# A change to a kernel

A Trainium2 kernel in raw Bass. Each change is traced through the code before it is run; then its result is given, and at the end why.

## The inputs

From the reference program:

~~~python
kernel_name = 'mk_pixart_resid_d1_seqx_r2_48d257'
~~~

The reference program's inputs, by name, type and shape:

~~~text
x: float32 [8, 512, 512]
ctx_1024: float32 [8, 512, 512]
cond_1024: float32 [8, 512]
L0_xcond_fusion_W: float32 [512, 1024]
L0_xcond_fusion_b: float32 [512]
L0_xcond_ln_gamma: float32 [512]
L0_xcond_ln_beta: float32 [512]
L0_ffn_W_fc: float32 [2048, 512]
L0_ffn_ln_w: float32 [2048]
L0_ffn_ln_b: float32 [2048]
L0_ffn_W_proj: float32 [512, 2048]
~~~

## The kernel

This version passes the check below. Parts that the changes do not touch are left out, as marked.

~~~python
from contextlib import ExitStack
import concourse.bass as bass
from concourse import mybir
F32 = mybir.dt.float32
F32R = mybir.dt.float32r
BF16 = mybir.dt.bfloat16
F16 = mybir.dt.float16
ALU = mybir.AluOpType
ACT = mybir.ActivationFunctionType
AX_X = mybir.AxisListType.X
RADD = bass.bass_isa.ReduceOp.add
NB = 8
S = 512
HID = 2048
L = 4
KC = 4
# ... lines 17 to 30 left out
JOBS = [
    (0, 0, 0), (1, 0, 0), (0, 0, 1), (0, 1, 1), (1, 0, 1), (0, 0, 2), (0, 1, 2),
    (1, 1, 1), (0, 0, 3), (0, 1, 3), (1, 1, 2), (1, 0, 2), (2, 0, 0), (1, 1, 3),
    (1, 0, 3), (2, 0, 1), (2, 1, 1), (3, 0, 0), (2, 0, 2), (2, 1, 2), (3, 0, 1),
    (3, 1, 1), (2, 1, 3), (2, 0, 3), (3, 1, 2), (3, 0, 2), (4, 0, 0), (3, 1, 3),
    (3, 0, 3), (4, 0, 1), (4, 1, 1), (5, 0, 0), (4, 0, 2), (4, 1, 2), (5, 0, 1),
    (5, 1, 1), (4, 0, 3), (4, 1, 3), (5, 0, 2), (5, 1, 2), (6, 0, 0), (5, 0, 3),
    (5, 1, 3), (6, 0, 1), (6, 1, 1), (7, 0, 0), (6, 0, 2), (6, 1, 2), (7, 0, 1),
    (7, 1, 1), (6, 0, 3), (7, 0, 2), (7, 1, 2), (6, 1, 3), (7, 0, 3), (7, 1, 3),
]
NJ = len(JOBS)
JOB = {j: k for k, j in enumerate(JOBS)}
FIRST = [JOB[(b, 0, 0)] for b in range(NB)]
ORDER = [0, 1, None] + list(range(2, NJ))
SLOTS = range(6, len(ORDER) + 5)
TAILS = [(b, d, l) for b, dd, l in JOBS for d in ((0, 1) if l == 0 else (dd,))]
TAIL = {t: n for n, t in enumerate(TAILS)}
def place(t):
    return 2 * (t[0] % 2) + t[1]
def job(s):
    return ORDER[s] if 0 <= s < len(ORDER) else None
def tail(s):
    return None if job(s) is None or job(s) == NJ - 1 else TAIL[JOBS[job(s)]]
def tail_b(s):
    return TAIL[(JOBS[job(s)][0], 1, 0)] if job(s) is not None and JOBS[job(s)][2] == 0 else None
def batch(s):
    return JOBS[job(s)][0] if job(s) is not None and JOBS[job(s)][2] == 0 else None
def even(b):
    return b is not None and b % 2 == 0
def measured(s):
    if even(batch(s + 5)):
# ... lines 62 to 72 stand in the diff
    ("x", 1, 1), ("x", 1, 3), ("V", 3), ("T", 0, 0), ("T", 0, 1), ("T", 1, 1), ("T", 1, 0), ("h", 0, 0), ("h", 0, 1),
    ("W", 1), ("W", 2), ("h", 0, 2), ("h", 0, 3), ("h", 1, 3), ("h", 1, 0), ("h", 1, 2), ("h", 1, 1), ("T", 3, 1),
    ("T", 2, 1), ("T", 2, 0), ("T", 3, 0), ("G", 0), ("W", 3), ("h", 2, 1), ("h", 2, 2), ("h", 2, 0), ("h", 2, 3),
    ("h", 3, 2), ("h", 3, 3), ("h", 3, 1), ("T", 4, 0), ("h", 3, 0), ("T", 4, 1), ("h", 4, 2), ("h", 4, 0),
    ("h", 4, 1), ("h", 4, 3), ("T", 5, 0), ("T", 5, 1)]
START_NORM = [("x", 0, 0), ("x", 1, 0), ("h", 0, 0), ("h", 0, 1), ("h", 1, 1), ("h", 1, 0), ("h", 3, 1), ("h", 2, 1),
    ("h", 2, 0), ("h", 3, 0)]
START_FEAT = [("x", 0, 0), ("x", 0, 2), ("x", 0, 1), ("x", 0, 3), ("x", 1, 0), ("x", 1, 1), ("x", 1, 2), ("x", 1, 3),
    ("h", 0, 1), ("h", 0, 0), ("h", 0, 2), ("h", 0, 3), ("h", 1, 0), ("h", 1, 3), ("h", 1, 2), ("h", 1, 1),
    ("h", 2, 2), ("h", 2, 0), ("h", 2, 1), ("h", 2, 3)]
START_LOW = [("x", 0, 0), ("x", 0, 1), ("x", 0, 2), ("x", 0, 3), ("x", 1, 0), ("x", 1, 1), ("x", 1, 2), ("x", 1, 3),
    ("h", 0, 0), ("h", 0, 1), ("h", 0, 2), ("h", 0, 3), ("h", 1, 0), ("h", 1, 2), ("h", 1, 3), ("h", 1, 1),
    ("h", 2, 0), ("h", 2, 1), ("h", 2, 2), ("h", 2, 3), ("h", 3, 2)]
START_STAT = [("h", 0, 0), ("h", 0, 1), ("h", 1, 1), ("h", 1, 0), ("h", 3, 1), ("h", 2, 1), ("h", 2, 0), ("h", 3, 0)]
START_INV = [("h", 0, 0), ("h", 0, 1), ("h", 1, 1), ("h", 1, 0), ("h", 3, 1), ("h", 2, 1), ("h", 2, 0), ("h", 3, 0)]
WEIGHT_D = [(0, 1), (0, 0), (1, 0), (2, 1), (3, 1), (3, 3), (3, 2)]
WEIGHT_P = [(0, 2), (0, 3), (1, 3), (2, 0), (1, 2), (1, 1), (2, 3), (3, 0), (2, 2)]
def subject(who, s):
    return tail(s) if who == "f" else tail_b(s) if who == "b" else batch(s)
def order(first, pattern):
    out = list(first)
    for s in SLOTS:
        for who, o, n in pattern:
            if subject(who, s - o) is not None:
                out.append(("x" if who == "x" else "h", subject(who, s - o), n))
    return out
def layer(b):
    return -1 if b[0] == "x" else TAILS[b[1]][2]
SUM_SLOT = 23
ROW_SLOT = (4, 7)
USERS = []
for _u in START_RING:
    USERS += [_u + (0,), _u + (1,)] if _u[0] == "T" else [_u]
for _s in SLOTS:
    if _s == SUM_SLOT:
        USERS.append(("M",))
    if _s in ROW_SLOT:
        USERS.append(("G", ROW_SLOT.index(_s)))
    for _what, _who, _o, _n in RING_SLOT:
        _i = subject(_who, _s - _o)
        if _i is not None and _what == "T":
            USERS += [("T", _i, _n, 0), ("T", _i, _n, 1)]
        elif _i is not None and (_who == "x" or TAILS[_i][2] < 3):
            USERS.append(("x" if _who == "x" else "h", _i, _n))
USERS += [("F", _u, _h) for _u in range(4) for _h in (0, 1)]
USERS += [("T", LAST, _n, _i) for _n in (0, 1) for _i in (0, 1)]
BANK = {u: n for n, u in enumerate(USERS)}
T1N = {u: n for n, u in enumerate(u for u in USERS if u[0] == "T")}
T2N = {u: n for n, u in enumerate(u for u in USERS if u[0] in "xh")}
NBACK = len(T2N)
NORMED = {u: n + 1 for n, u in enumerate(u for u in order(START_NORM, NORM_SLOT) if 0 <= layer(u) < 3)}
HIGHS = {u: n + 1 for n, u in enumerate(u for u in order(START_FEAT, FEAT_SLOT) if layer(u) < 3)}
RESID = {u: n + 1 for n, u in enumerate(u for u in order(START_FEAT, FEAT_SLOT) if 0 <= layer(u) < 3)}
LOWS = {u: n + 1 for n, u in enumerate(u for u in order(START_LOW, LOW_SLOT) if layer(u) < 3)}
STATS = {u: n + 1 for n, u in enumerate(order(START_STAT, STAT_SLOT) + [("h", LAST, 0), ("h", LAST, 1)])}
INVS = {u: n + 1 for n, u in enumerate(order(START_INV, INV_SLOT) + [("h", LAST, 0), ("h", LAST, 1)])}
SHIFTS = {u: n + 1 for n, u in enumerate(u for u in INVS if layer(u) < 3)}
NTOK = {}
for _u in order(START_NORM, NORM_SLOT):
    if layer(_u) < 3:
# ... lines 133 to 140 left out
def pixart_block(nc, x, xt, wt, cond, fwt, fb, gamma, beta, fct, lnw, lnb, pjt, out):
# ... lines 142 to 148 left out
    ctx, p0, p1, p2, p3, p4 = ExitStack(), ExitStack(), ExitStack(), ExitStack(), ExitStack(), ExitStack()
    def sb(stack, name, shape, dt=F32):
        return stack.enter_context(nc.sbuf_tensor(name, shape, dt))
    def sem(name):
        return ctx.enter_context(nc.semaphore(name))
    ident = sb(ctx, "ident", [128, 128])
    nhalf = sb(ctx, "nhalf", [128, 4])
    ones = sb(ctx, "ones", [128, 1])
    condt = sb(ctx, "condt", [128, L, KC])
    gam = sb(ctx, "gam", [128, KC])
    bet = sb(ctx, "bet", [128, KC])
    asum = sb(ctx, "asum", [128, 32])
    ssum = sb(ctx, "ssum", [128, 2])
    tot = sb(ctx, "tot", [128, 2])
    th = sb(ctx, "th", [128, 2])
    nth = sb(ctx, "nth", [128, 2])
    bn = sb(ctx, "bn", [128, 2, 4, 9])
    rs = sb(ctx, "rs", [128, 4, 4])
    nm = sb(ctx, "nm", [128, 4, 4])
    nb = sb(ctx, "nb", [128, 4, 4])
    bnp = sb(ctx, "bnp", [128, 8, 2, 9])
    rsp = sb(ctx, "rsp", [128, 8, 2])
    nmp = sb(ctx, "nmp", [128, 8, 2])
    mvp = sb(ctx, "mvp", [128, 8, 2, 2])
    mvx = sb(ctx, "mvx", [128, 2, 4, 2])
    nbp = sb(ctx, "nbp", [128, 8, 2])
    mv = sb(ctx, "mv", [128, 2, 4, 2])
    cnd = sb(ctx, "cnd", [128, L, KC])
    ncnd = sb(ctx, "ncnd", [128, L, KC])
    fbb = sb(ctx, "fbb", [128, 512])
    rl = sb(ctx, "rl", [128, NB, 2, 4])
# ... lines 180 to 192 left out
    AH, AL = {}, {}
    for s in (0, 1, 3, 2):
        AH[s] = sb(p1, f"AH{s}", [128, KC, S], F32R)
        AL[s] = sb(p1, f"AL{s}", [128, KC, S], F32R)
    H = [sb(p1, f"H{s}", [128, KC, S]) for s in range(4)]
# ... lines 198 to 223 left out
    x18 = sb(p2, "x18", [128, 512])
    sq = sb(p2, "sq", [128, 512])
    FUH = sb(p2, "FUH", [128, 8, 512], F32R)
    FUL = sb(p2, "FUL", [128, 8, 512], F32R)
    FCA = sb(p2, "FCA", [128, 2, 4, 512], F32R)
    PJA = sb(p2, "PJA", [128, 8, 512], F32R)
    FCB = sb(p2, "FCB", [128, 2, 4, 512], F32R)
    hc = [sb(p2, f"hc{i}", [128, 8, 128]) for i in range(2)]
    xr = [sb(p2, f"xr{i}", [128, 512]) for i in range(3)]
    n1 = sb(p2, "n1", [128, 512])
    PJB = sb(p2, "PJB", [128, 8, 512], F32R)
    hch = [sb(p2, f"hch{i}", [128, 8, 128], F32R) for i in range(2)]
    hcl = [sb(p2, f"hcl{i}", [128, 8, 128], F32R) for i in range(2)]
    xl16 = [sb(p2, f"xl{i}", [128, KC, S], F16) for i in range(2)]
    x1 = [sb(p2, f"x1{i}", [128, 512]) for i in range(4)]
    xh.append(sb(p2, "xh1", [128, KC, S], F32R))
    glx = sb(p2, "glx", [128, 4, S], F32R)
    gh = [sb(p2, f"gh{i}", [128, S], F32R) for i in range(3)]
    gl = [sb(p2, f"gl{i}", [128, S], F32R) for i in range(3)]
    g = [sb(p2, f"g{i}", [128, S]) for i in range(2)]
    ob = [sb(p2, f"ob{i}", [128, 512]) for i in range(4)]
    acc = [sb(p2, f"acc{i}", [128, S]) for i in range(2)]
    acq = [sb(p2, f"acq{i}", [128, S]) for i in range(2)]
    cB = sb(p2, "cB", [128, 512])
    c1 = sb(p2, "c1", [128, 512])
    x1 += [sb(p2, f"x1{i}", [128, 512]) for i in range(4, 8)] + [x18]
    gh += [xh[0][:, k, :] for k in range(4)] + [hch[0][:, 0:4, :].rearrange("p a t -> p (a t)")]
    gl += [glx[:, k, :] for k in range(4)] + [hcl[0][:, 0:4, :].rearrange("p a t -> p (a t)")]
    FC = [FCA[:, k, :, :].rearrange("p c n -> p (c n)") for k in range(2)]
    FC += [FCB[:, k, :, :].rearrange("p c n -> p (c n)") for k in range(2)]
# ... lines 254 to 262 stand in the diff
    xt_v = xt.rearrange("b (k p) t -> b p k t", p=128)
    xrow_v = xrow_hbm.rearrange("b r (i p) -> b r p i", p=128)
    fct_v = fct.rearrange("(k p) (c n) -> p k c n", p=128, n=512)
    pjt_v = pjt.rearrange("(k p) n -> p k n", p=128)
    fwt_v = fwt.rearrange("(k p) n -> p k n", p=128)
    PIECES = [fct_v[:, k, c, :] for k in range(4) for c in range(4)] + [pjt_v[:, k, :] for k in range(16)]
    SOURCE = [fwt_v[:, k, :] for k in range(8)] + PIECES
    HOME = [wfu[i, :, k, :] for k in range(8) for i in range(2)]
    HOME += [wfc[:, k, c, :] for k in range(4) for c in range(4)] + [wpj[:, k, :] for k in range(16)]
    s_gp, s_fr = sem("s_gp"), sem("s_fr")
    s_bp, s_tot, s_mm, s_t1, s_t2 = sem("s_bp"), sem("s_tot"), sem("s_mm"), sem("s_t1"), sem("s_t2")
    f_fu, f_t1, f_fc, f_pj, f_st, f_cc = (
        sem(n) for n in ("f_fu", "f_t1", "f_fc", "f_pj", "f_st", "f_cc"))
    s_wh, s_y, s_t, s_nt, s_xn, s_ah, s_h, s_abs = (
        sem(n) for n in ("s_wh", "s_y", "s_t", "s_nt", "s_xn", "s_ah", "s_h", "s_abs"))
    s_ph, s_sg, s_rc = sem("s_ph"), sem("s_sg"), sem("s_rc")
    f_xh, f_g, f_hi, f_sq, f_ev = (sem(n) for n in ("f_xh", "f_g", "f_hi", "f_sq", "f_ev"))
    s_wd, s_nc, s_cn, s_a, s_sf, s_sc, s_bs, s_ag, s_nm = (
        sem(n) for n in ("s_wd", "s_nc", "s_cn", "s_a", "s_sf", "s_sc", "s_bs", "s_ag", "s_nm"))
    s_al, s_xs, s_xa, s_xm, s_ss, s_th = (
        sem(n) for n in ("s_al", "s_xs", "s_xa", "s_xm", "s_ss", "s_th"))
    s_gv, s_gs, s_ct = sem("s_gv"), sem("s_gs"), sem("s_ct")
    f_sh, f_sp, f_x1, f_b1, f_a1, f_n1, f_xl = (
        sem(n) for n in ("f_sh", "f_sp", "f_x1", "f_b1", "f_a1", "f_n1", "f_xl"))
    f_lo, f_s1, f_mu, f_ms, f_vg, f_v2, f_xb, f_bw, f_bl, f_cs, f_last = (
        sem(n) for n in ("f_lo", "f_s1", "f_mu", "f_ms", "f_vg", "f_v2", "f_xb", "f_bw", "f_bl", "f_cs", "f_last"))
    s_c, s_wp, s_p, s_v, s_rs, s_nb, s_xr, s_xb, s_pp, s_pl = (
        sem(n) for n in ("s_c", "s_wp", "s_p", "s_v", "s_rs", "s_nb", "s_xr", "s_xb", "s_pp", "s_pl"))
    s_w0, s_b32, s_wa, s_xv = sem("s_w0"), sem("s_b32"), sem("s_wa"), sem("s_xv")
    s_gb, s_ws = sem("s_gb"), sem("s_ws")
    s_xc, s_xk, s_xh, s_xl = sem("s_xc"), sem("s_xk"), sem("s_xh"), sem("s_xl")
# ... lines 294 to 314 left out
    block = ctx.enter_context(nc.Block())
# ... lines 316 to 318 left out
    def _(e):
        def claim(n):
# ... lines 321 to 323 left out
            if u[0] == "T" and layer(u) == 3:
                e.wait_ge(s_bs, 2 * STATS[("h", u[1], u[2])] - 1 + u[3])
            elif u[0] == "T":
                e.wait_ge(s_nt, 2 * NORMED[("h", u[1], u[2])] - 1 + u[3])
            elif u[0] == "F":
# ... lines 329 to 337 left out
            else:
                e.wait_ge(s_al, LOWS[u])
        def shift(l):
            n = BANK[("W", l)]
            claim(n)
            e.wait_ge(s_rc, BY_ROW.index(l) + 1)
            for m in range(KC):
                r = e.matmul(RING[n % 5][:, m:m + 1], bw[l][:, m * 128:(m + 1) * 128], ones[:], start=True, stop=True)
            r.then_inc(s_bp, 1)
        def fold_row(l):
            n = BANK[("V", l)]
            claim(n)
            e.wait_ge(s_b32, 2)
            for q in range(KC):
                e.wait_ge(d_w[l][q], 16)
                r = e.matmul(RING[n % 5][32 * q:32 * q + 32, :], bet32[:, q, :], RAW[l][:, q, :], start=True, stop=True)
            r.then_inc(s_fr, 1)
        def add_up():
            n = BANK[("M",)]
            claim(n)
            e.wait_ge(s_ss, 2)
            e.matmul(RING[n % 5][:, 0:2], ones[:].broadcast_to([128, 128]), ssum[:], start=True, stop=True).then_inc(s_tot, 1)
        def add_rows(h):
            n = BANK[("G", h)]
# ... lines 362 to 364 left out
            for q in range(KC):
                r = e.matmul(RING[n % 5][32 * q:32 * q + 32, :], gb[:, q, :], xbuf1[:, q, :], start=True, stop=True)
            r.then_inc(s_gp, 1)
        def mm(k, m):
            if k is None:
                return
            b, d, l = JOBS[k]
            s, i = place(JOBS[k]), 4 * k + m
# ... lines 373 to 375 left out
            for q in range(KC):
                if m == 0 and l == 0 and b >= 2:
                    e.wait_ge(s_xl, 2 * (b - 2) + 1 + q // 2)
                elif m == 0:
                    e.wait_ge(s_al, LOWS[("x", b, q) if l == 0 else ("h", TAIL[(b, d, l - 1)], q)])
# ... lines 381 to 389 left out
                for w, a in ((WH[l], AH[s]), (WL[l], AH[s]), (WH[l], AL[s])):
# ... lines 391 to 393 left out
        def tokens(tau, pr):
            if tau is None:
                return
            t = TAILS[tau]
            s, k = place(t), JOB[(t[0], 0, 0)] if t[2] == 0 else JOB[t]
# ... lines 399 to 404 left out
            for i in range(2):
                n, c = BANK[("T", tau, pr, i)], (2 * pr + i) * 128
                claim(n)
                for m in range(KC):
                    r = e.transpose(RING[n % 5][:, m * 128:(m + 1) * 128], H[s][:, m, c:c + 128], ident[:])
                r.then_inc(s_t1, 1)
        def back(what, idx, m):
            if idx is None or layer((what, idx)) == 3:
                return
            n, w = BANK[(what, idx, m)], NTOK[(what, idx)] % 2
            if what == "h":
                e.wait_ge(s_nt, 2 * max(NORMED[("h", idx, 0)], NORMED[("h", idx, 1)]))
            else:
                e.wait_ge(s_xn, 4 * idx + 2)
            claim(n)
            for i in range(4):
                r = e.transpose(RING[n % 5][:, i * 128:(i + 1) * 128], ntok[w][:, i, m * 128:(m + 1) * 128], ident[:])
            r.then_inc(s_t2, 1)
# ... lines 423 to 425 left out
        def first_back():
            for h in range(2):
# ... lines 428 to 430 left out
                for m in range(KC):
                    n = BANK[("x", 0, m)]
                    for i in (2 * h, 2 * h + 1):
                        r = e.transpose(RING[n % 5][:, i * 128:(i + 1) * 128], ntok[0][:, i, m * 128:(m + 1) * 128], ident[:])
                    if h == 1:
                        r.then_inc(s_t2, 1)
            unread(6)
        def fuse(u, h):
            e.wait_ge(f_sp, u + 1)
            if u < 4:
                claim(BANK[("F", u, h)])
# ... lines 442 to 473 left out
        def fc_three_tiles():
# ... lines 475 to 477 left out
            fc_of_first(slice(0, 384))
        def fc(j):
# ... lines 480 to 483 left out
            if j == 0:
                fc_of_first(slice(384, 512)).then_inc(f_fc, 1)
# ... lines 486 to 497 left out
        def proj(j):
# ... lines 499 to 506 left out
            for t in range(4):
                if b > 0 and c == 0:
                    e.wait_ge(f_ev, 4 * b - 3 + t)
                for a in (gh, gl):
                    r = e.matmul(PROJ[t][:], a[BUFFER[j]][:, t * 128:(t + 1) * 128], PJ[c], start=(c == 0 and a is gh),
                                 stop=(c == NC - 1 and a is gl))
            r.then_inc(f_pj, 1)
        def proj_left(t):
            for j in range(LEFT, NB * NC):
                e.wait_ge(f_hi, j + 1)
                e.wait_ge(f_lo, j + 1)
                for a in (gh, gl):
                    r = e.matmul(PROJ[t][:], a[BUFFER[j]][:, t * 128:(t + 1) * 128], PJ[j % NC], start=False,
                                 stop=(j == NB * NC - 1 and a is gl))
            r.then_inc(f_pl, 1)
        def moments(b):
# ... lines 523 to 527 left out
            for p, a in ((TURNED, acc), (PS[2], acq)):
# ... lines 529 to 531 left out
        def sums(h):
# ... lines 533 to 537 left out
            for k in range(8 * h, 8 * h + 8):
                q = k % 4
                r = e.matmul(PS[2][32 * q:32 * q + 6, :], wb[:, k, :], PJ[k].bitcast(BF16)[:, 1::2], start=(k < 4),
# ... lines 541 to 549 left out
        back("x", 1, 2)
        back("x", 1, 0)
        back("x", 1, 1)
        mm(0, 3)
        back("x", 1, 3)
# ... lines 555 to 562 left out
        back("h", 0, 0)
        back("h", 0, 1)
        shift(1)
        mm(1, 3)
        shift(2)
        back("h", 0, 2)
        back("h", 0, 3)
        back("h", 1, 3)
        back("h", 1, 0)
        mm(2, 0)
        back("h", 1, 2)
        back("h", 1, 1)
        mm(2, 1)
        tokens(3, 1)
        tokens(2, 1)
        mm(2, 2)
        tokens(2, 0)
        tokens(3, 0)
        mm(2, 3)
        add_rows(0)
        shift(3)
        back("h", 2, 1)
        back("h", 2, 2)
        back("h", 2, 0)
        mm(3, 0)
        back("h", 2, 3)
        mm(3, 1)
        back("h", 3, 2)
        back("h", 3, 3)
        mm(3, 2)
        back("h", 3, 1)
        tokens(4, 0)
        back("h", 3, 0)
        mm(3, 3)
        tokens(4, 1)
        mm(4, 0)
        mm(4, 1)
        back("h", 4, 2)
        back("h", 4, 0)
        back("h", 4, 1)
        back("h", 4, 3)
        mm(4, 2)
        tokens(5, 0)
        tokens(5, 1)
        mm(4, 3)
        for s in SLOTS:
            if s in ROW_SLOT:
                add_rows(ROW_SLOT.index(s))
            if s == SUM_SLOT:
                add_up()
# ... lines 613 to 622 stand in the diff
            back("h", tail_b(s - 3), 0)
            tokens(tail(s - 1), 0)
            tokens(tail_b(s - 1), 0)
            mm(job(s), 3)
            tokens(tail_b(s - 2), 1)
            tokens(tail(s - 1), 1)
        fuse(0, 0)
        fuse(0, 1)
        fuse(1, 0)
        fuse(1, 1)
        fuse(2, 0)
        feat(0)
        fuse(2, 1)
        fuse(3, 0)
        feat(1)
        fuse(3, 1)
        feat(2)
        tokens(LAST, 0)
        tokens(LAST, 1)
        sums(0)
        feat(3)
        fc_three_tiles()
        sums(1)
        for j in range(NB * NC):
            b, c = j // NC, j % NC
            fc(j)
            if b > 0 and c == 1:
                moments(b - 1)
            if b + 1 < NB and c in FUSE_AT:
                fuse(4 * b + 4 + FUSE_AT.index(c), 0)
            if b + 1 < NB and c - 1 in FUSE_AT:
# ... lines 654 to 656 left out
            if behind(j) is not None:
# ... lines 658 to 666 left out
    def _(e):
        def high_weights(k):
            e.wait_ge(d_w[0][k], 16)
            e.activation(WH[0][:, k, :], RAW[0][:, k, :], ACT.Copy).then_inc(s_wa, 1)
        def split(l, k):
# ... lines 672 to 674 left out
            e.activation(WH[l][:, k, :], RAW[l][:, k, :], ACT.Copy, scale=gam[:, k:k + 1]).then_inc(s_wh, 1)
        def gates(k, m):
            if k is None:
# ... lines 678 to 681 left out
            bias = condt if l == 0 else cnd
# ... lines 683 to 691 left out
            e.activation(yb[i % 5][:], GATE[c][:], ACT.Sigmoid, bias=ncnd[:, l, m:m + 1], scale=-1.0).then_inc(s_y, 1)
            e.activation(GATE[c][:], GATE[c][:], ACT.Tanh, bias=bias[:, l, m:m + 1]).then_inc(s_t, 1)
        def norm(tau, pr):
            if tau is None or layer(("h", tau)) == 3:
# ... lines 696 to 699 left out
            if w >= 2 and NORMED[p] < NORMED[("h", tau, 1 - pr)]:
                e.wait_ge(s_t2, max(T2N[(*NTOK_OF[w - 2], m)] for m in range(KC)) + 1)
            for i in range(2):
                e.activation(ntok[w % 2][:, 2 * pr + i, :], RING[BANK[("T", tau, pr, i)] % 5][:], ACT.Identity,
                             bias=nbp[:, r, i:i + 1], scale=rsp[:, r, i:i + 1]).then_inc(s_nt, 1)
        def norm_x(b):
            if b is None:
                return
            w = NTOK[("x", b)]
            if b > 0:
                e.wait_ge(s_xb, b + 2)
            if w >= 2:
                e.wait_ge(s_t2, max(T2N[(*NTOK_OF[w - 2], m)] for m in range(KC)) + 1)
            for i in (0, 2) if b == 0 else range(4):
                if b == 0:
                    e.wait_ge(s_xb, i // 2 + 1)
                e.activation(ntok[w % 2][:, i, :], (xbuf1 if b == 1 else xbuf)[:, i, :], ACT.Identity, bias=nb[:, b % 2, i:i + 1],
                             scale=rs[:, b % 2, i:i + 1]).then_inc(s_xn, 1)
                if b == 0:
                    high_weights(3 * (i // 2))
        def feature(what, idx, m):
            if idx is None or layer((what, idx)) == 3:
                return
            u = (what, idx, m)
            n, s = BANK[u] % 5, 2 * (idx % 2) if what == "x" else place(TAILS[idx])
            e.wait_ge(s_t2, T2N[u] + 1)
            if what == "h":
                e.activation(H[s][:, m, :], RING[n][:], ACT.Identity, bias=bet[:, m:m + 1],
                             scale=gam[:, m:m + 1]).then_inc(s_h, 1)
            e.activation(AH[s][:, m, :], RING[n][:], ACT.Copy).then_inc(s_ah, 1)
        def high_x(b, h):
            if b is None:
                return
            s, p = 2 * (b % 2), slice(2 * h, 2 * h + 2)
            e.wait_ge(s_xk, 4 * (b - 2) + 2 * h + 2)
# ... lines 735 to 740 stand in the diff
        def high(n):
            r = MADE[n]
            e.wait_ge(s_ct, n + 1)
            if n == 0:
                e.wait_ge(d_row, 16 * 3)
            if r >= 3:
                e.wait_ge(d_res[r % 3], 16 * (r // 3))
            e.activation(res[r % 3][:], raw[n % 2][:], ACT.Copy).then_inc(s_ph, 1)
        def take_row(l):
            e.wait_ge(s_fr, BY_ROW.index(l) + 1)
            e.activation(bw[l], RING[BANK[("V", l)] % 5][:], ACT.Copy).then_inc(s_rc, 1)
        def sign(n):
            r = MADE[n]
            e.wait_ge(s_pl, n + 1)
            e.wait_ge(d_res[r % 3], 16 * (r // 3))
            e.activation(res[r % 3][:], stg2[n % 2][:], ACT.Sign).then_inc(s_sg, 1)
        def made(s):
            if PREP0 < s <= PREP0 + 8:
                high(s - PREP0 - 1)
            if PREP0 + 8 < s <= PREP0 + NPREP:
                sign(s - PREP0 - 1)
        def sizes(s, i):
            if ABS0 <= s < ABS0 + 16:
                absolute(2 * (s - ABS0) + i)
        def whole(u):
            i = u % 2
            e.wait_ge(d_hc[i], 16 * (u // 2) + 16)
            if u >= 2:
                e.wait_ge(f_fu, 2 * u - 2)
            if u == 0:
                e.wait_ge(s_mm, 4 * JOB[(7, 0, 3)] + 4)
            e.activation(hch[i][:], hc[i][:], ACT.Copy).then_inc(f_sh, 1)
        def unit_feat(u):
# ... lines 774 to 781 left out
            e.activation(xh[b % 2][:, :, t * 128:(t + 1) * 128], TURNED[:].rearrange("p (a t) -> p a t", a=KC),
                         ACT.Copy, scale=LIFT).then_inc(f_xh, 1)
        def hidden(j):
# ... lines 785 to 788 left out
            e.activation(g[j % 2][:], HIDDEN[j % 2][:], ACT.Gelu, scale=1.0 / LIFT).then_inc(f_g, 1)
            e.wait_ge(f_g, j + 1)
            if FORMER[j] is not None:
# ... lines 792 to 798 left out
            e.activation(gh[BUFFER[j]][:], g[j % 2][:], ACT.Copy, scale=wcol[:, c:c + 1]).then_inc(f_hi, 1)
# ... lines 800 to 802 left out
        def evacuate(u):
# ... lines 804 to 811 left out
            e.activation(ob[t][:], PROJ[t][:], ACT.Copy, scale=rg[:, b % 2, t:t + 1]).then_inc(f_ev, 1)
        def mean_part(u):
# ... lines 814 to 816 left out
            e.activation(g[u % 2][:], c1[:], ACT.Copy, scale=sg[:, (NB - 1) % 2, u % 4:u % 4 + 1]).then_inc(f_mp, 1)
# ... lines 818 to 820 left out
        feature("x", 0, 0)
        feature("x", 0, 2)
        feature("x", 0, 1)
        feature("x", 0, 3)
# ... lines 825 to 833 left out
        feature("x", 1, 0)
# ... lines 835 to 837 left out
        feature("x", 1, 1)
        feature("x", 1, 2)
        gates(0, 3)
        feature("x", 1, 3)
# ... lines 842 to 850 left out
        norm(1, 1)
        gates(1, 2)
        feature("h", 0, 1)
        feature("h", 0, 0)
        norm(1, 0)
        gates(1, 3)
        feature("h", 0, 2)
        feature("h", 0, 3)
        feature("h", 1, 0)
        feature("h", 1, 3)
        feature("h", 1, 2)
        feature("h", 1, 1)
        gates(2, 0)
        gates(2, 1)
        split(3, 2)
        norm(3, 1)
        split(3, 3)
        norm(2, 1)
        gates(2, 2)
        norm(2, 0)
        norm(3, 0)
        gates(2, 3)
        feature("h", 2, 2)
        feature("h", 2, 0)
        feature("h", 2, 1)
        feature("h", 2, 3)
        for s in SLOTS:
            sizes(s, 0)
            norm(tail_b(s - 4), 0)
            gates(job(s - 2), 0)
            feature("h", tail_b(s - 5), 2)
# ... lines 882 to 892 stand in the diff
            if s == 57:
                whole(0)
            sizes(s, 1)
            made(s)
            norm(tail(s - 3), 0)
            gates(job(s - 2), 3)
            high_x(batch(s), 1)
            norm(tail_b(s - 4), 1)
        whole(1)
        whole(2)
        whole(3)
        unit_feat(0)
        unit_feat(1)
        unit_feat(2)
        unit_feat(3)
        whole(4)
        for j in range(NB * NC):
            b, c = j // NC, j % NC
            hidden(j)
            if b > 0 and c == 2:
                for t in range(4):
                    evacuate(4 * b - 4 + t)
            if b + 1 < NB and c - 3 in FUSE_AT:
                unit_feat(4 * b + 4 + FUSE_AT.index(c - 3))
            if c - 1 in FUSE_AT and 4 * b + 5 + FUSE_AT.index(c - 1) < NU:
                whole(4 * b + 5 + FUSE_AT.index(c - 1))
        for u in (NU - 2, NU - 1):
            mean_part(u)
    @block.vector
    def _(e):
        def blend(k, m):
            if k is None:
# ... lines 925 to 928 left out
            e.scalar_tensor_tensor(GATE[c][:], yb[i % 5][:], 1.0, GATE[c][:], ALU.subtract, ALU.mult, reverse0=True).then_inc(s_p, 1)
        def scan(k, m):
            if k is None:
# ... lines 932 to 937 left out
            if l > 0:
                rv = slice(None, None, -1) if d else slice(None)
                e.tensor_tensor_scan(yb[i % 5][:, rv], ab[c][:, rv], GATE[c][:, rv], 0.0, ALU.mult, ALU.add).then_inc(s_sc, 1)
                return
            s = 2 * (b % 2)
            if b >= 2 and m == 0:
                e.wait_ge(d_hs[s], stored((b - 2, 0, 3)))
                e.wait_ge(d_hs[s + 1], stored((b - 2, 1, 3)))
                e.wait_ge(s_t1, max(T1N[("T", TAIL[(b - 2, i, 3)], p, 1)] for i in (0, 1) for p in (0, 1)) + 1)
            e.tensor_tensor_scan(H[s][:, m, :], ab[c][:], GATE[c][:], 0.0, ALU.mult, ALU.add).then_inc(s_sf, 1)
            e.tensor_tensor_scan(H[s + 1][:, m, :][:, ::-1], ab[c][:, ::-1], GATE[c][:, ::-1], 0.0, ALU.mult,
                                 ALU.add).then_inc(s_sc, 1)
        def stats(tau, pr):
            if tau is None:
                return
            n = STATS[("h", tau, pr)] - 1
            r = n % 8
            for i in range(2):
                u = ("T", tau, pr, i)
                e.wait_ge(s_t1, T1N[u] + 1)
                e.bn_stats(bnp[:, r, i, 0:6], RING[BANK[u] % 5][:]).then_inc(s_bs, 1)
            for i in range(2):
                e.wait_ge(s_bs, 2 * n + i + 1)
                e.bn_aggr(mvp[:, r, i, :], bnp[:, r, i, :]).then_inc(s_ag, 1)
        def low(what, idx, m):
            if idx is None or layer((what, idx)) == 3:
                return
            u = (what, idx, m)
            s = 2 * (idx % 2) if what == "x" else place(TAILS[idx])
            e.wait_ge(s_ah, HIGHS[u])
            e.tensor_tensor(AL[s][:, m, :], RING[BANK[u] % 5][:], AH[s][:, m, :].bitcast(F32), ALU.subtract).then_inc(s_al, 1)
        def low_x(b, h):
            if b is None:
                return
# ... lines 972 to 977 stand in the diff
                            ALU.add).then_inc(s_xv, 1)
        def input_stats(b):
            if b is None:
                return
            r = b % 2
            if b == 0:
                e.wait_ge(s_c, 4)
                for h in range(2):
                    for i in (2 * h, 2 * h + 1):
                        e.wait_ge(d_x0[i], 16)
                        e.bn_stats(bn[:, 0, i, 0:6], xbuf[:, i, :]).then_inc(s_xs, 1)
                    for i in (2 * h, 2 * h + 1):
                        e.wait_ge(s_xs, i + 1)
                        e.bn_aggr(mvx[:, 0, i, :], bn[:, 0, i, :]).then_inc(s_xa, 1)
                    p = slice(2 * h, 2 * h + 2)
                    e.wait_ge(s_xa, 2 * h + 2)
                    e.tensor_scalar(nm[:, 0, p], mvx[:, 0, p, 0], -1.0, None, ALU.mult).then_inc(s_xm, 1)
                return
            for i in range(4):
                if i == 0:
                    e.wait_ge(d_x1 if b == 1 else d_xb, 16 if b == 1 else 16 * (b - 1))
                if i == 0 and b >= 4:
                    e.wait_ge(d_xo, 32 * (b - 3))
                e.bn_stats(bn[:, r, i, 0:6], (xbuf1 if b == 1 else xbuf)[:, i, :]).then_inc(s_xs, 1)
            for i in range(4):
                e.wait_ge(s_xs, 4 * b + i + 1)
                e.bn_aggr(mvx[:, r, i, :], bn[:, r, i, :]).then_inc(s_xa, 1)
        def high_weights(k):
            e.wait_ge(d_w[0][k], 16)
            e.tensor_copy(WH[0][:, k, :], RAW[0][:, k, :]).then_inc(s_w0, 1)
        def low_weights(l, k):
# ... lines 1009 to 1012 left out
            if l == 0:
                e.tensor_tensor(WL[0][:, k, :], RAW[0][:, k, :], WH[0][:, k, :].bitcast(F32), ALU.subtract).then_inc(s_wd, 1)
                return
            e.wait_ge(s_fr, BY_ROW.index(l) + 1)
            e.scalar_tensor_tensor(WL[l][:, k, :], RAW[l][:, k, :], gam[:, k:k + 1], WH[l][:, k, :].bitcast(F32), ALU.mult,
                                   ALU.subtract).then_inc(s_wd, 1)
        def biases(l):
            e.wait_ge(s_bp, l)
            e.tensor_tensor(cnd[:, l, :], RING[BANK[("W", l)] % 5][:, 0:KC], condt[:, l, :], ALU.add).then_inc(s_cn, 1)
            e.scalar_tensor_tensor(ncnd[:, l, :], RING[BANK[("W", l)] % 5][:, 0:KC], -1.0, condt[:, l, :], ALU.mult,
                                   ALU.subtract).then_inc(s_cn, 1)
# ... lines 1024 to 1030 left out
        def bias_rows(h):
            dst = (raw0[0:2, :], xbuf1[0:2, 0, :])[h]
            part = RING[BANK[("G", h)] % 5]
# ... lines 1034 to 1046 left out
        def center(n):
            e.wait_ge(d_raw[n % 2], 16 * (n // 2) + 16)
            e.wait_ge(d_fb, 32 if n < 4 else 48)
            e.scalar_tensor_tensor(raw[n % 2][:], raw[n % 2][:], gam[:, n % KC:n % KC + 1], fbb[:], ALU.mult,
                                   ALU.subtract).then_inc(s_ct, 1)
        def thresholds():
            e.wait_ge(s_tot, 1)
            e.tensor_scalar(th[:], RING[BANK[("M",)] % 5][:, 0:2], 1.0 / (512 * HID), 1e-6, ALU.mult, ALU.add).then_inc(s_ss, 1)
# ... lines 1055 to 1058 left out
        def cut(u):
            i = u % 2
            e.wait_ge(f_sh, u + 1)
            e.tensor_tensor(hcl[i][:], hc[i][:], hch[i][:].bitcast(F32), ALU.subtract).then_inc(f_sp, 1)
# ... lines 1063 to 1087 left out
        def unit_norm(u):
# ... lines 1089 to 1092 left out
            e.tensor_scalar(n1[:], x1[u % NX1][:], mv[:, r, 0, 0:1], rs[:, r, 0:1], ALU.subtract, ALU.mult).then_inc(f_n1, 1)
        def unit_lo(u):
# ... lines 1095 to 1100 left out
            sl = slice(t * 128, (t + 1) * 128)
            e.scalar_tensor_tensor(xl16[b % 2][:, :, sl], TURNED[:].rearrange("p (a t) -> p a t", a=KC), LIFT,
                                   xh[b % 2][:, :, sl].bitcast(F32), ALU.mult, ALU.subtract).then_inc(f_xl, 1)
        def low_part(j):
            c = j % NC
            e.wait_ge(f_hi, j + 1)
            if FORMER[j] is not None:
# ... lines 1108 to 1110 left out
            e.scalar_tensor_tensor(gl[BUFFER[j]][:], g[j % 2][:], wcol[:, c:c + 1], gh[BUFFER[j]][:].bitcast(F32), ALU.mult,
                                   ALU.subtract).then_inc(f_lo, 1)
# ... lines 1113 to 1135 left out
        def columns():
# ... lines 1137 to 1140 left out
            e.tensor_tensor(wrest[:], wbcol[:], piece[0], ALU.subtract).then_inc(f_bl, 1)
# ... lines 1142 to 1144 left out
            e.tensor_tensor(wrest[:], wrest[:], piece[1], ALU.subtract).then_inc(f_bl, 1)
            e.wait_ge(f_bl, 2)
            e.tensor_copy(piece[2], wrest[:]).then_inc(f_bw, 1)
        def sum_rows():
            e.wait_ge(f_cc, 2)
            e.tensor_copy(ob[3][0:102, :], PS[2][0:102, :]).then_inc(f_cs, 1)
# ... lines 1151 to 1156 left out
        def deviation(b):
# ... lines 1158 to 1161 left out
            for i, p in enumerate((TURNED, PS[2])):
# ... lines 1163 to 1172 left out
            e.tensor_tensor(vge[:, r, :], veg[:, r, :], msq[:, r, :], ALU.subtract).then_inc(f_v2, 1)
# ... lines 1174 to 1186 left out
        low("x", 0, 0)
        low("x", 0, 1)
        low("x", 0, 2)
        low_weights(1, 0)
        low("x", 0, 3)
# ... lines 1192 to 1197 left out
        low("x", 1, 0)
        scan(0, 2)
        low("x", 1, 1)
        low("x", 1, 2)
        blend(0, 3)
        low("x", 1, 3)
# ... lines 1204 to 1214 left out
        low("h", 0, 0)
        low("h", 0, 1)
        biases(1)
        scan(1, 2)
        low("h", 0, 2)
        low("h", 0, 3)
        blend(1, 3)
        biases(2)
        low("h", 1, 0)
        scan(1, 3)
        low("h", 1, 2)
        low("h", 1, 3)
        low("h", 1, 1)
        stats(3, 1)
        blend(2, 0)
        stats(2, 1)
        scan(2, 0)
        stats(2, 0)
        blend(2, 1)
        stats(3, 0)
        blend(2, 2)
        scan(2, 1)
        scan(2, 2)
        low_weights(3, 1)
        biases(3)
        bias_rows(0)
        blend(2, 3)
        low_weights(3, 3)
        low("h", 2, 0)
        low("h", 2, 1)
        scan(2, 3)
        low("h", 2, 2)
        blend(3, 0)
        low("h", 2, 3)
        scan(3, 0)
        low_weights(3, 2)
# ... lines 1251 to 1265 stand in the diff
            blend(job(s - 2), 2)
            stats(tail(s - 3), 1)
            scan(job(s - 2), 2)
            input_stats(measured(s))
            low_x(batch(s), 0)
            if s == ABS0 + 16:
                sums_abs()
            if s == 57:
                cut(0)
            if s == 58:
                cut(1)
            blend(job(s - 2), 3)
            centred(s)
            scan(job(s - 2), 3)
            blend(job(s - 1), 0)
            low("h", tail_b(s - 4), 2)
            scan(job(s - 1), 0)
            blend(job(s - 1), 1)
            if s == 8:
                bias_rows(1)
            if s == 24:
                thresholds()
        resid(0, 0)
        resid(0, 1)
        cut(2)
        unit_norm(0)
        resid(1, 0)
        resid(1, 1)
        cut(3)
        unit_lo(0)
# ... lines 1296 to 1348 left out
    def _(e):
        def minus():
            e.wait_ge(d_c, 48)
            e.wait_ge(s_b32, 1)
            e.tensor_copy(bet32[:, :, 0], bet[:]).then_inc(s_b32, 1)
            e.tensor_scalar(ncnd[:, 0, :], condt[:, 0, :], -1.0, 1.0, ALU.mult, ALU.mult).then_inc(s_nc, 1)
        def keep(k, m):
            if k is None:
# ... lines 1357 to 1361 left out
        def add(k, m):
            if k is None or JOBS[k][2] == 0:
                return
            b, d, l = JOBS[k]
            s, i = place(JOBS[k]), 4 * k + m
            e.wait_ge(s_sc, i + 1)
            e.wait_ge(s_h, RESID[("h", TAIL[(b, d, l - 1)], m)])
            e.tensor_tensor(H[s][:, m, :], H[s][:, m, :], yb[i % 5][:], ALU.add).then_inc(s_v, 1)
        def inv(tau, pr):
            if tau is None:
                return
            p = ("h", tau, pr)
            b, d, l = TAILS[tau]
# ... lines 1375 to 1384 left out
        def low_weights(l, k):
# ... lines 1386 to 1391 left out
            if l > 0:
                e.wait_ge(s_fr, BY_ROW.index(l) + 1)
                e.tensor_scalar(RAW[l][:, k, :], RAW[l][:, k, :], gam[:, k:k + 1], None, ALU.mult).then_inc(s_ws, 1)
                e.wait_ge(s_ws, sum(w[0] > 0 for w in WEIGHT_P[:WEIGHT_P.index((l, k)) + 1]))
            e.tensor_tensor(WL[l][:, k, :], RAW[l][:, k, :], WH[l][:, k, :].bitcast(F32), ALU.subtract).then_inc(s_wp, 1)
        def columns_of_rows():
            e.wait_ge(d_c, 48)
            e.wait_ge(s_gb, 1)
            e.tensor_scalar(gb[:, :, 0], gam[:], 1.0 / 512, None, ALU.mult).then_inc(s_gb, 1)
            e.tensor_copy(gb[:, :, 1], bet[:]).then_inc(s_gb, 1)
        def inv_x(b):
            if b is None:
                return
            r = b % 2
            if b == 0:
                for h in range(2):
                    p = slice(2 * h, 2 * h + 2)
# ... lines 1409 to 1424 left out
        def center_x(b, q):
            if b is None:
# ... lines 1427 to 1430 left out
            e.tensor_tensor(xbuf[:, q, :], xbuf[:, q, :], xrow[:, 0, :], ALU.subtract).then_inc(s_xc, 1)
        def scale_x(b, q):
            if b is None:
# ... lines 1434 to 1436 left out
        def excess(n):
# ... lines 1438 to 1446 left out
            e.tensor_tensor(stg2[n % 2][:], raw[n % 2][:], stg2[n % 2][:], ALU.subtract).then_inc(s_pl, 1)
        def rest(n):
# ... lines 1449 to 1452 left out
            e.tensor_tensor(res[(r + 1) % 3][:], raw[n % 2][:], res[r % 3][:].bitcast(F32), ALU.subtract).then_inc(s_pl, 1)
# ... lines 1454 to 1542 left out
        for s in SLOTS:
            add(job(s - 3), 1)
            inv(tail(s - 4), 1)
# ... lines 1546 to 1560 left out
            inv(tail(s - 3), 0)
# ... lines 1562 to 1598 left out
    def _(e):
# ... lines 1600 to 1630 left out
        def store(t):
            b, d, l = t
            s = place(t)
            e.wait_ge(s_v, ADDS[JOB[t]])
            e.dma_start(hs[b, :, KC * d:KC * d + KC, :], H[s][:]).then_inc(d_hs[s], 16)
# ... lines 1636 to 1700 left out
        e.dma_start(gam[:], gamma).then_inc(d_c, 16)
        e.dma_start(bet[:], beta).then_inc(d_c, 16)
# ... lines 1703 to 1712 left out
        for s in SLOTS:
# ... lines 1714 to 1728 left out
            if job(s - 3) is not None and JOBS[job(s - 3)][2] == 3:
# ... lines 1730 to 1732 left out
            if measured(s - 1) is not None:
# ... lines 1734 to 1784 left out
    ctx.close()
def kernel(**inputs):
# ... lines 1787 to 1791 left out
    cols = lambda v: v.reshape(-1, 128).T
    data = {
# ... lines 1794 to 1797 left out
        "fwt": a["L0_xcond_fusion_W"].T,
# ... lines 1799 to 1801 left out
        "fct": a["L0_ffn_W_fc"].T,
        "lnw": cols(a["L0_ffn_ln_w"]),
        "lnb": cols(a["L0_ffn_ln_b"]),
        "pjt": a["L0_ffn_W_proj"].T,
# ... lines 1806 to 1816 left out
~~~

## The check

Each version is built for the chip and then run in the instruction-level simulator with its race detector on. The run must end, and the outputs must be finite and agree with the reference within bounds. A version can fail by a data race, a semaphore race, a deadlock, NaN or inf, wrong values, a read of memory that it has not written, or a refusal by the build. The simulator fills memory that was never written with NaN and refuses most reads of bytes that still belong to an earlier tile. The race detector takes semaphore waits and drains, with what follows from them, as order. Queue order serves between TensorE's matmuls and transposes, except in the row-tile case below; on another engine it does not order a compute instruction's write after an earlier compute instruction's read, whatever the distance. It also counts as data races, when nothing orders them, two engines on one PSUM bank and 32-partition quadrant, reads included; two matmuls from different row tiles of one tiling mode into one bank and quadrant; and two Pool instructions in which different Q7 cores both read or both write the same 16 partitions, the cores being counted from each operand's start partition. A wait on an engine's compute instruction covers its earlier compute instructions. Most reads of SBUF or PSUM bytes last written under another tensor's name are refused, padding included.

## Change 1, to the kernel above

~~~diff
--- before.py
+++ after.py
@@ -62,11 +62,11 @@
         return batch(s + 5)
     return batch(s + 3) + 1 if even(batch(s + 3)) else None
 LAST = len(TAILS) - 1
-RING_SLOT = [("B", "b", 3, 2), ("B", "f", 2, 2), ("B", "f", 2, 0), ("B", "f", 2, 1), ("B", "b", 3, 3), ("B", "f", 2, 3),
+RING_SLOT = [("B", "b", 3, 2), ("B", "f", 2, 0), ("B", "f", 2, 1), ("B", "b", 3, 3), ("B", "f", 2, 2), ("B", "f", 2, 3),
     ("B", "b", 3, 1), ("B", "b", 3, 0), ("T", "f", 1, 0), ("T", "b", 1, 0), ("T", "b", 2, 1), ("T", "f", 1, 1)]
 NORM_SLOT = [("b", 4, 0), ("f", 4, 1), ("f", 3, 0), ("b", 4, 1)]
-FEAT_SLOT = [("b", 5, 2), ("f", 4, 2), ("f", 4, 0), ("f", 4, 1), ("b", 5, 3), ("f", 4, 3), ("b", 5, 1), ("b", 5, 0)]
-LOW_SLOT = [("f", 4, 2), ("f", 4, 0), ("f", 4, 1), ("b", 5, 3), ("b", 5, 1), ("f", 4, 3), ("b", 5, 0), ("b", 4, 2)]
+FEAT_SLOT = [("b", 5, 2), ("f", 4, 0), ("f", 4, 1), ("b", 5, 3), ("f", 4, 2), ("f", 4, 3), ("b", 5, 1), ("b", 5, 0)]
+LOW_SLOT = [("f", 4, 0), ("f", 4, 1), ("b", 5, 3), ("b", 5, 1), ("f", 4, 2), ("f", 4, 3), ("b", 5, 0), ("b", 4, 2)]
 STAT_SLOT = [("f", 3, 0), ("b", 3, 0), ("b", 4, 1), ("f", 3, 1)]
 INV_SLOT = [("f", 4, 1), ("f", 3, 0), ("b", 4, 1), ("b", 3, 0)]
 START_RING = [("x", 0, 0), ("x", 0, 1), ("x", 0, 2), ("x", 0, 3), ("V", 1), ("V", 2), ("x", 1, 2), ("x", 1, 0),
@@ -254,9 +254,14 @@
     FC16 = [FC[k].bitcast(BF16)[:, 1::2] for k in range(4)]
     PJ = [PJA[:, k, :] for k in range(8)] + [PJB[:, k, :] for k in range(8)]
     p2.close()
-    PS = [ctx.enter_context(nc.psum_tensor(f"ps{i}", [128, 512], F32)) for i in range(8)]
+    ps = ctx.enter_context(nc.psum_tensor("ps", [128, 8, 512], F32))
+    PS = [ps[:, i, :] for i in range(8)]
     GATE = PS[0:3]
-    RING = [PS[(7, 3, 4, 5, 6)[(i - BANK[("F", 3, 1)]) % 5]] for i in range(5)]
+    RING_PS = [(7, 3, 4, 5, 6)[(i - BANK[("F", 3, 1)]) % 5] for i in range(5)]
+    RING = [PS[i] for i in RING_PS]
+    def two_banks(n):
+        i = RING_PS[n % 5]
+        return ps[:, 7:2:-4, :] if i == 7 else ps[:, i:i + 2, :]
     TURNED, HIDDEN, PROJ = PS[0], (PS[1], PS[7]), PS[3:7]
     FUSED = {(u, h): RING[BANK[("F", u, h)] % 5] if u < 4 else PS[2] for u in range(NU) for h in range(2)}
     x_v = x.rearrange("b (i p) d -> b p i d", p=128)
@@ -613,10 +618,10 @@
             mm(job(s), 0)
             back("h", tail_b(s - 3), 2)
             mm(job(s), 1)
-            back("h", tail(s - 2), 2)
             back("h", tail(s - 2), 0)
             back("h", tail(s - 2), 1)
             back("h", tail_b(s - 3), 3)
+            back("h", tail(s - 2), 2)
             back("h", tail(s - 2), 3)
             mm(job(s), 2)
             back("h", tail_b(s - 3), 1)
@@ -735,6 +740,15 @@
             if h == 0:
                 e.wait_ge(s_mm, 4 * JOB[(b - 2, 0, 3)] + 4)
             e.activation(AH[s][:, p, :], xbuf[:, p, :], ACT.Copy).then_inc(s_xh, 1)
+        def feature_pair(idx, p):
+            if idx is None or layer(("h", idx)) == 3:
+                return
+            n, s = BANK[("h", idx, 2 * p)], place(TAILS[idx])
+            for m in (2 * p, 2 * p + 1):
+                e.wait_ge(s_t2, T2N[("h", idx, m)] + 1)
+                e.activation(H[s][:, m, :], RING[BANK[("h", idx, m)] % 5][:], ACT.Identity, bias=bet[:, m:m + 1],
+                             scale=gam[:, m:m + 1]).then_inc(s_h, 1)
+            e.activation(AH[s][:, 2 * p:2 * p + 2, :], two_banks(n), ACT.Copy).then_inc(s_ah, 2)
         def absolute(n):
             e.wait_ge(d_ab[n % 2], 16 * (n // 2) + 16)
             e.activation(stg2[n % 2][:], stg2[n % 2][:], ACT.Abs, accum_out=asum[:, n:n + 1]).then_inc(s_abs, 1)
@@ -882,11 +896,9 @@
             norm(tail(s - 4), 1)
             gates(job(s - 2), 1)
             high_x(batch(s), 0)
-            feature("h", tail(s - 4), 2)
-            feature("h", tail(s - 4), 0)
-            feature("h", tail(s - 4), 1)
+            feature_pair(tail(s - 4), 0)
             feature("h", tail_b(s - 5), 3)
-            feature("h", tail(s - 4), 3)
+            feature_pair(tail(s - 4), 1)
             feature("h", tail_b(s - 5), 1)
             feature("h", tail_b(s - 5), 0)
             gates(job(s - 2), 2)
@@ -972,6 +984,13 @@
             s, p = 2 * (b % 2), slice(2 * h, 2 * h + 2)
             e.wait_ge(s_xh, 2 * (b - 2) + h + 1)
             e.tensor_tensor(AL[s][:, p, :], xbuf[:, p, :], AH[s][:, p, :].bitcast(F32), ALU.subtract).then_inc(s_xl, 1)
+        def low_pair(idx, p):
+            if idx is None or layer(("h", idx)) == 3:
+                return
+            s, m = place(TAILS[idx]), slice(2 * p, 2 * p + 2)
+            e.wait_ge(s_ah, HIGHS[("h", idx, 2 * p + 1)])
+            e.tensor_tensor(AL[s][:, m, :], two_banks(BANK[("h", idx, 2 * p)]), AH[s][:, m, :].bitcast(F32),
+                            ALU.subtract).then_inc(s_al, 2)
         def first_rows(i):
             e.wait_ge(s_xb, i // 2 + 1)
             e.tensor_scalar(ntok[0][:, i, :], xbuf[:, i, :], rs[:, 0, i:i + 1], nb[:, 0, i:i + 1], ALU.mult,
@@ -1251,15 +1270,13 @@
         blend(3, 1)
         low("h", 3, 2)
         for s in SLOTS:
-            low("h", tail(s - 4), 2)
             low_x(batch(s - 1), 1)
             scan(job(s - 2), 1)
-            low("h", tail(s - 4), 0)
-            low("h", tail(s - 4), 1)
+            low_pair(tail(s - 4), 0)
             low("h", tail_b(s - 5), 3)
             stats(tail(s - 3), 0)
             low("h", tail_b(s - 5), 1)
-            low("h", tail(s - 4), 3)
+            low_pair(tail(s - 4), 1)
             stats(tail_b(s - 3), 0)
             low("h", tail_b(s - 5), 0)
             stats(tail_b(s - 4), 1)
~~~

### Trace

1. Hunks, in order.
 - `RING_SLOT`, `FEAT_SLOT`, `LOW_SLOT`: chunk 2 of an "f" tail moves from before chunks 0 and 1 to just before chunk 3. This renumbers `BANK`, `T2N`, `HIGHS`, `RESID` and `LOWS`.
 - PSUM: eight tensors become one `ps` [128, 8, 512]; `RING_PS` and `two_banks(n)` are new.
 - PE slot loop: `back("h", tail(s - 2), 2)` moves after `back("h", tail_b(s - 3), 3)`.
 - ScalarE: `feature_pair` is added, with two H activations (`s_h` +1 each) and one two-bank copy into `AH` (`s_ah` +2). It replaces four `feature` calls per slot.
 - VectorE: `low_pair` is added, with one two-bank subtract into `AL` (`s_al` +2). It replaces four `low` calls.
 - `START_RING`, `START_FEAT`, `START_LOW` and the straight-line PE start are not touched.

2. Do the tables agree with the loops?
 - PE order is b2, f0, f1, b3, f2, f3, b1, b0, the same as `RING_SLOT`.
 - ScalarE order is b2, pair 0 (f0, f1), b3, pair 1 (f2, f3), b1, b0, the same as `FEAT_SLOT`.
 - VectorE order is pair 0, b3, b1, pair 1, b0, then b(4,2), the same as `LOW_SLOT`.
 - Increments of 2 match two table entries each. The counts agree.

3. Is `two_banks` right over the wrap? The ring runs 7, 3, 4, 5, 6 in rotation. For i = 3, 4, 5 the slice is i, i+1. For i = 6 it is 6, 7, the ring's next bank. For i = 7, `ps[:, 7:2:-4, :]` gives 7, 3. So `two_banks(n)` is always the banks of users n and n+1. It names the right pair only if chunk 2p+1 is user n+1.

4. Operand legality. Each bank is 512 fp32 = 2 KiB, so the 8-bank tensor keeps 16 KiB per partition. The bank step is an element step along the partition, which the Trainium skill's SBUF page permits for dims after dim 0; its measured PSUM reads cover VectorE and ScalarE stepping to the next bank. `low_pair` has one PSUM input, inside the limit of one. Shapes are [128, 2, 512] on both sides. Nothing is refused here on the printed lines.

5. Are chunks 2p and 2p+1 adjacent for every tail that reaches a pair? In the slots, f0, f1 and f2, f3 are adjacent in `RING_SLOT`, and "M" and "G" users are added before the slot's list, never inside it. Those tails hold.

6. The first trips. `ORDER = [0, 1, None, 2, 3, 4, ...]` and `SLOTS` starts at 6.
 - s = 6: `tail(s - 4)` = tail(2), and job(2) is None. No pair.
 - s = 7: `tail(3)` is job 2, (0, 0, 1). `TAILS` begins (0,0,0), (0,1,0), (1,0,0), (1,1,0), (0,0,1), so its index is 4, layer 1. Both pairs run with idx 4.
 - Tail 4's transposes are not slot users: `START_RING` has `("h", 4, 2), ("h", 4, 0)` / `("h", 4, 1), ("h", 4, 3)`, and the PE start issues `back("h", 4, 2)`, 0, 1, 3.

7. Let ("h",4,2) be user N. Then h40 = N+1, h41 = N+2, h43 = N+3. Pair 0 reads N+1 and N+2, which is right. Pair 1 takes `n = BANK[("h", idx, 2 * p)]` = N, so `two_banks` covers N and N+1: chunk 2 and chunk 0. `AH[s][:, 3, :]` is made from chunk 0 in place of chunk 3. `H` chunk 3 is right, since it uses `BANK[("h", idx, m)]`. `low_pair(4, 1)` makes the same misread.

8. Is the stray read of bank N+1 ordered with the other engine using it?
 - VectorE: `low_pair(4, 0)` reads banks N+1 and N+2 after `e.wait_ge(s_ah, HIGHS[("h", idx, 2 * p + 1)])`, satisfied by pair 0's copy.
 - ScalarE: after pair 0, `feature("h", tail_b(2), 3)` is empty because job(2) is None. `feature_pair(4, 1)` follows at once, and its only waits are `s_t2` for chunks 2 and 3. Those transposes were issued before the slots and cannot depend on `low_pair(4, 0)` in slot 7.
 - No `s_al` wait lies between, and pair 0's `s_ah` comes before ScalarE's pair 1 copy. So the ScalarE read of N, N+1 and the VectorE read of N+1, N+2 have no order either way. They touch one bank on all four quadrants. The Trainium skill's PSUM page counts read against read from ScalarE and VectorE as a collision, and the check counts it as a data race.

9. Do both accesses get reached? VectorE in slot 7 runs `scan(job(5), 1)`, job 4 chunk 1; its gates are issued by ScalarE just before pair 0, and `mm(4, 1)` precedes the back calls on PE. Then comes `low_pair(4, 0)`. ScalarE's pair 1 needs only tail 4's transposes. Nothing printed holds either back.

10. Does slot 7 also stall?
 - `START_LOW` has 21 entries; slot 6 adds (3,3), (3,1), (3,0) for 24; slot 7 gives h40 = 25, h41 = 26, h42 = 27, h43 = 28.
 - After N+3 come T(5,0,0) = N+4 and T(5,0,1) = N+5, which takes h42's bank. The lookup of `u` in `claim` is left out; with five banks the earlier user is N, so its last branch waits for `s_al` ≥ 27.
 - VectorE reaches 26 with pair 0, then issues `stats(tail(s - 3), 0)`. For s = 7 this is stats(5, 0), which waits for T(5,0,1).
 - Pair 1, the one that would give 27 and 28, stands behind it. PE waits on VectorE and VectorE on PE: a hang. Before the change, chunk 2 was subtracted first, so T(5,0,1) could go.

11. Which is met first? The colliding reads run before VectorE blocks at `stats(5, 0)`, or beside that block, since ScalarE does not depend on it. Wrong values in `AH` chunk 3 would come later still.

12. Weighing: the missed start order of tail 4 produces an unordered two-engine read of one PSUM bank, certain in every schedule, followed by a wait cycle. The forecast is a data race first, with a hang as the nearest alternative if the run's end is judged before the race report.

Verdict before the run: it fails with a data race (chance of passing: 3 in 100).

### Result

The version failed with a data race.

~~~text
PsumBankConflict: PSUM bank conflict (core 0): DVE READ(ps) and the earlier Activation READ(ps) both use PSUM bank 6, partitions 0-31, and nothing orders them: the earlier instruction is Activation instruction #130 and engine DVE is only synchronized with Activation instructions through #127.
Prior Instruction I-9937 : ACT Activation out=[dt.float32r@AH0_set+1024:[[2048, 128], [1, 1024]]] in=[dt.float32@ps_set+2560:[[4096, 128], [1, 1024]], 0, 1, 0] func=ActivationFunctionType.Copy  update:S[s_ah]+=2
Current Instruction I-13329 : DVE TensorTensor out=[dt.float32r@AL0_set:[[2048, 128], [1, 1024]]] in=[dt.float32@ps_set+3072:[[4096, 128], [1, 1024]], dt.float32@AH0_set:[[2048, 128], [1, 1024]]] op=AluOpType.subtract  update:S[s_al]+=2
~~~

## Trying a fix

Steps 7 and 8: Activation #130 (`ps_set+2560`, banks 5, 6) is `feature_pair(4, 1)`; DVE (`ps_set+3072`, banks 6, 7) is `low_pair(4, 0)`. The start needs order 0, 1, 2, 3. Same dependency as step 10: from slot 23, `stats(tail(s - 3), 0)` needs chunk 2's bank before pair 1.

~~~diff
--- before.py
+++ after.py
@@ -74,6 +74,6 @@
     ("W", 1), ("W", 2), ("h", 0, 2), ("h", 0, 3), ("h", 1, 3), ("h", 1, 0), ("h", 1, 2), ("h", 1, 1), ("T", 3, 1),
     ("T", 2, 1), ("T", 2, 0), ("T", 3, 0), ("G", 0), ("W", 3), ("h", 2, 1), ("h", 2, 2), ("h", 2, 0), ("h", 2, 3),
-    ("h", 3, 2), ("h", 3, 3), ("h", 3, 1), ("T", 4, 0), ("h", 3, 0), ("T", 4, 1), ("h", 4, 2), ("h", 4, 0),
-    ("h", 4, 1), ("h", 4, 3), ("T", 5, 0), ("T", 5, 1)]
+    ("h", 3, 2), ("h", 3, 3), ("h", 3, 1), ("T", 4, 0), ("h", 3, 0), ("T", 4, 1), ("h", 4, 0), ("h", 4, 1),
+    ("h", 4, 2), ("h", 4, 3), ("T", 5, 0), ("T", 5, 1)]
 START_NORM = [("x", 0, 0), ("x", 1, 0), ("h", 0, 0), ("h", 0, 1), ("h", 1, 1), ("h", 1, 0), ("h", 3, 1), ("h", 2, 1),
     ("h", 2, 0), ("h", 3, 0)]
@@ -603,7 +603,7 @@
         mm(4, 0)
         mm(4, 1)
-        back("h", 4, 2)
         back("h", 4, 0)
         back("h", 4, 1)
+        back("h", 4, 2)
         back("h", 4, 3)
         mm(4, 2)
@@ -1275,7 +1275,7 @@
             low_pair(tail(s - 4), 0)
             low("h", tail_b(s - 5), 3)
-            stats(tail(s - 3), 0)
             low("h", tail_b(s - 5), 1)
             low_pair(tail(s - 4), 1)
+            stats(tail(s - 3), 0)
             stats(tail_b(s - 3), 0)
             low("h", tail_b(s - 5), 0)
~~~

Both starting pairs now occupy consecutive banks. T(5,0,1) claims chunk 0, which pair 0 frees. In a slot with b chunks, T(f,0,1) is user 9 and claims f2, user 4; pair 1 now frees it before the statistics wait. The orders of `LOW_SLOT` and `STAT_SLOT` stay unchanged. What remains is a wait in a left-out line that the later statistics could close into a cycle, or trouble with the 7-to-3 view. A pass is the likelier end. Chance of passing: 82 in 100.

The patched version passed the check.

The pass confirms that the three edits together clear the collision and leave no wait cycle; the patched version was not run on a chip. It cures the fault and keeps both pair reads. It gives up `stats(tail(s - 3), 0)` ahead of pair 1. The try's user 9 and user 4 hold only in a slot that has the f chunks as well as the b chunks: where the f tail is of layer 3, as for `tail_b(13)` and `tail(14)`, T(f,0,1) is user 5 and follows b2. No run tested that move alone: the hang it answers was never reported, and it rests on the left-out lookup in `claim`, which the cause and forecast state without saying so.

## Why change 1 failed

The deciding rule is from the check and the Trainium skill's PSUM page: two engines on one bank and quadrant collide, reads included. Before the change the same start order was harmless, since `feature` and `low` read one bank each, by `BANK[u]`, and `low` waited for that chunk's copy.

The page measured ScalarE read against VectorE read as `PSUM_COLLISION`, so a chip is harmed where the two reads overlap in time; chunk 3 of `AH` would also be wrong.

The second fault, read from the code and not shown by a run, has its own rule: VectorE may not wait for a transpose whose bank is freed only by a later VectorE instruction. A slot with all eight feature chunks gives them places 0 to 7, and T(f,0,1) place 9. Its bank is that of place 4: b3 before the change, which was subtracted before the statistics, and f2 after it, which pair 1 freed behind them. This counts on `claim` waiting for the user five places back.

The trace in hindsight. The forecast was right. Steps 6 to 8 decided it and hold: tail 4 comes from `START_RING`, pair 1 covers places N and N+1, and no wait separates it from VectorE's pair 0.

Step 10's hang rests on a lookup in `claim` that is left out, and no run reported it. Its counts hold: 24 after slot 6, then 25 to 28. In the patched version chunk 0 takes place N, so T(5,0,1) needs 25, which pair 0 supplies ahead of `stats(5, 0)`.

The trace looked for that stall at the start and did not follow it into the slots. Reordering the start alone leaves it there by the same reading. TensorE's slot 21 has `tail_b(18)` = (3, 1, 0) and `tail(19)` = (2, 0, 2), so all eight chunks are present, and VectorE meets all of them but b2 in slot 23. Step 5's adjacency in the slots holds, but adjacency says nothing of when a bank is freed.

Step 4's finding on legality is borne out for the build, and the pass bears out the values read through the 7-to-3 view of step 3.

To carry over. When per-chunk PSUM reads are merged into one read of neighbouring banks, check that every user of the pair, those placed by a separate start table included, has its two chunks in consecutive ring places, in the order in which the merged read takes them. Then recount which user frees each bank, and see that no engine waits for a bank's next user before its own instruction that frees that bank.
